# A change to a kernel

A Trainium2 kernel in raw Bass. Each change is traced through the code before it is run; then its result is given, and at the end why.

## The inputs

From the reference program:

~~~python
kernel_name = 'mk_adaln_d2_jaxref_r8_1eb60a'
~~~

The reference program's inputs, by name, type and shape:

~~~text
L0_attn_x: float32 [1, 2048, 128]
L0_attn_Wq: float32 [128, 128]
L0_attn_Wk: float32 [128, 128]
L0_attn_Wv: float32 [128, 128]
L0_attn_Wo: float32 [128, 128]
L0_attn_Wbet: float32 [128, 16]
L0_attn_Wf: float32 [128, 16]
L0_attn_norm_w: float32 [128]
L0_ffn_qw: float32 [128, 128]
L0_ffn_qb: float32 [128]
L0_ffn_kw: float32 [128, 32]
L0_ffn_kb: float32 [32]
L0_ffn_vw: float32 [128, 32]
L0_ffn_vb: float32 [32]
L0_ffn_ow: float32 [128, 128]
L0_ffn_ob: float32 [128]
L0_ffn_gate_w: float32 [128, 8]
L0_ffn_w1: float32 [8, 128, 256]
L0_ffn_w2: float32 [8, 256, 128]
L0_ffn_norm1_w: float32 [128]
L0_ffn_norm2_w: float32 [128]
L0_c: float32 [1, 128]
L0_wmod: float32 [128, 768]
L1_attn_Wq: float32 [8, 128, 128]
L1_attn_bq: float32 [8, 128]
L1_attn_Wk: float32 [8, 128, 128]
L1_attn_bk: float32 [8, 128]
L1_attn_Wv: float32 [8, 128, 128]
L1_attn_bv: float32 [8, 128]
L1_attn_Wo: float32 [8, 128, 128]
L1_attn_bo: float32 [8, 128]
L1_attn_ln1_s: float32 [8, 128]
L1_attn_ln1_b: float32 [8, 128]
L1_attn_Wf1: float32 [8, 128, 512]
L1_attn_bf1: float32 [8, 512]
L1_attn_Wf2: float32 [8, 512, 128]
L1_attn_bf2: float32 [8, 128]
L1_attn_ln2_s: float32 [8, 128]
L1_attn_ln2_b: float32 [8, 128]
L1_ffn_gate_w: float32 [8, 128]
L1_ffn_w1: float32 [8, 128, 352]
L1_ffn_w2: float32 [8, 352, 128]
L1_ffn_w3: float32 [8, 128, 352]
L1_c: float32 [1, 128]
L1_wmod: float32 [128, 768]
~~~

## The kernel

This version passes the check below. Parts that the changes do not touch are left out, as marked.

~~~python
import math
import struct
from contextlib import ExitStack
import concourse.bass as bass
from concourse import mybir
F32 = mybir.dt.float32
BF16 = mybir.dt.bfloat16
I32 = mybir.dt.int32
ALU = mybir.AluOpType
ACT = mybir.ActivationFunctionType
AX = mybir.AxisListType
P = 128
T = 2048
D = 128
NT = T // P
CH = 512
NC = T // CH
TPC = CH // P
H0, HD = 16, 8
NKV, REP = 4, 4
E0, F0 = 8, 256
CAP = int(1.25 * T * 2 / E0)
# ... lines 23 to 26 left out
        self.eng, self.sem, self.n = eng, sem, 0
    def link(self, ins):
        self.n += 1
        ins.then_inc(self.sem, 1)
        self.eng.wait_ge(self.sem, self.n)
# ... lines 32 to 34 left out
def build(nc, A, out):
    ctx = ExitStack()
    with ctx:
        def sb(name, shape, dt=F32, stack=ctx):
            return stack.enter_context(nc.sbuf_tensor(name, shape, dt))
        def sem(name):
            return ctx.enter_context(nc.semaphore(name))
        PS = ctx.enter_context(nc.psum_tensor("PS", [P, 8, CH], F32))
        X = sb("X", [P, NT, D])
        Y = sb("Y", [P, NT, D])
        XN = sb("XN", [P, NT, D])
        H = sb("H", [P, NT, D])
        HT = sb("HT", [P, T])
        ident = sb("ident", [P, P])
        st = sb("st", [P, NT, 6])
        ag = sb("ag", [P, NT, 2])
        vh = sb("vh", [P, NT])
        rs = sb("rs", [P, NT])
        mhalf = sb("mhalf", [P, NT])
        nm1 = sb("nm1", [P, NT])
        nb = sb("nb", [P, NT])
        modr = sb("modr", [P, 2, 6, D])
        modc = sb("modc", [P, 2, 6])
# ... lines 58 to 70 left out
        def norm_set(tag, **kw):
            s = {n: sem(f"s_{n}{tag}") for n in ("stat", "rstd", "normed", "normg", "turned", "feat", "tok") if n not in kw}
            s.update(kw)
            return s
        SM = norm_set("M")
        S4 = dict(SM, feat=sem("s_feat4"))
        def upto(k, c):
            return NC * k + c + 1
        def tiles(c):
            return range(TPC * c, TPC * c + TPC)
        def ts_(c):
            return slice(TPC * c, TPC * c + TPC)
        def cs(c):
            return slice(CH * c, CH * c + CH)
        def norm_stats(v, chain, S_, src, c, eps, rms):
            for t in tiles(c):
                last = v.bn_stats(st[:, t, :], src[:, t, :])
            chain.link(last)
            for t in tiles(c):
                last = v.bn_aggr(ag[:, t, :], st[:, t, :])
            chain.link(last)
            if rms:
                chain.link(v.tensor_tensor(vh[:, ts_(c)], ag[:, ts_(c), 0], ag[:, ts_(c), 0], ALU.mult))
                chain.link(v.tensor_tensor(vh[:, ts_(c)], vh[:, ts_(c)], ag[:, ts_(c), 1], ALU.add))
                v.tensor_scalar(vh[:, ts_(c)], vh[:, ts_(c)], eps, None, ALU.add).then_inc(S_["stat"], 1)
            else:
                v.tensor_scalar(vh[:, ts_(c)], ag[:, ts_(c), 1], eps, None, ALU.add).then_inc(S_["stat"], 1)
        def norm_rstd(g, chain, S_, k, c, rms):
            g.wait_ge(S_["stat"], upto(k, c))
            a = ts_(c)
            g.tensor_scalar(nm1[:, a], ag[:, a, 0], 0.0 if rms else -1.0, None, ALU.mult)
            chain.link(g.tensor_tensor(rs[:, a], vh[:, a], mhalf[:, a], ALU.pow))
            g.tensor_tensor(nb[:, a], nm1[:, a], rs[:, a], ALU.mult).then_inc(S_["rstd"], 1)
        def norm_pow(g, S_, k, c):
            g.wait_ge(S_["stat"], upto(k, c))
            g.tensor_tensor(rs[:, ts_(c)], vh[:, ts_(c)], mhalf[:, ts_(c)], ALU.pow).then_inc(S_["rstd"], 1)
        def v_norm_apply(v, S_, src, k, c):
            v.wait_ge(S_["rstd"], upto(k, c))
            for t in tiles(c):
                last = v.tensor_scalar(XN[:, t, :], src[:, t, :], ag[:, t, 0:1], rs[:, t:t + 1], ALU.subtract, ALU.mult)
            last.then_inc(S_["normed"], 1)
        def norm_apply(a, S_, src, k, c):
            a.wait_ge(S_["rstd"], upto(k, c))
            for t in tiles(c):
                last = a.activation(XN[:, t, :], src[:, t, :], ACT.Identity, scale=rs[:, t:t + 1],
                                    bias=nb[:, t:t + 1])
            last.then_inc(S_["normed"], 1)
        def norm_turn(pe, S_, k, c, free=None):
            pe.wait_ge(S_["normed"], upto(k, c))
            pe.sem_inc(S_["normg"], 1)
            if free:
                pe.wait_ge(*free)
            for j, t in enumerate(tiles(c)):
                last = pe.transpose(PS[:, 7, P * j:P * j + P], XN[:, t, :], ident[:, :])
            last.then_inc(S_["turned"], 1)
        def norm_feat(a, S_, k, c, scale, bias):
            a.wait_ge(S_["turned"], upto(k, c))
            return a.activation(HT[:, cs(c)], PS[:, 7, :], ACT.Identity, scale=scale, bias=bias).then_inc(S_["feat"], 1)
        def norm_tok(v, chain, S_, k, c, scale, bias):
            v.wait_ge(S_["normg"], upto(k, c))
            a = ts_(c)
            m = v.tensor_tensor(H[:, a, :], XN[:, a, :], scale.unsqueeze(1).to_broadcast([P, TPC, D]), ALU.mult)
            if bias is not None:
                chain.link(m)
                m = v.tensor_tensor(H[:, a, :], H[:, a, :], bias.unsqueeze(1).to_broadcast([P, TPC, D]), ALU.add)
            m.then_inc(S_["tok"], 1)
        norms_w = {n: sb("g_" + n, [P, w]) for n, w in (("n1r", D), ("n1c", 1), ("n2r", D))}
        gw = {n: sb("g_" + n, [P, w]) for n, w in
# ... lines 139 to 144 stand in the diff
        SELQ = sb("SELQ", [NKV * HD, 3, 2, P], BF16)
        SELK = sb("SELK", [P, 3, P], BF16)
        kf = sb("kf", [P, HD])
        kones = sb("kones", [P, 3])
        s_gw, s_sel, s_kone = sem("s_gw"), sem("s_sel"), sem("s_kone")
        a0 = ExitStack()
# ... lines 151 to 197 left out
        def hb(ap, x):
            return ap[:, HH * HD * x:HH * HD * (x + 1)].rearrange("p (h i) -> p i h", h=HH).unsqueeze(3).to_broadcast([P, HD, HH, SCOL])
        def sp_pre(sp):
            for c in range(NC):
                sp.dma_start(X[:, ts_(c), :], A["L0_attn_x"][0].rearrange("(p s) d -> p s d", p=P)[:, ts_(c), :]).then_inc(s_xc[c], 16)
# ... lines 203 to 215 left out
        def g_pre(g, chain):
            chain.link(g.memset(ident[:, :], 0.0))
# ... lines 218 to 221 left out
            g.memset(mhalf[:, :], -0.5)
            chain.link(g.memset(eps1[:, :], 1e-6))
            g.affine_select(out=ident[:, :], in_=ident[:, :], compare_op=ALU.not_equal, fill=1.0,
# ... lines 225 to 240 left out
        def pe_turn_x(pe, c):
            pe.wait_ge(SM["normed"], c + 1)
            pe.sem_inc(SM["normg"], 1)
            if c >= 2:
                pe.wait_ge(SM["feat"], c - 1)
            for j, t in enumerate(tiles(c)):
                last = pe.transpose(PS[:, 6 + c % 2, P * j:P * j + P], XN[:, t, :], ident[:, :])
            last.then_inc(SM["turned"], 1)
        def pe_qkv(pe, c):
            pe.wait_ge(s_w0, 7 * 16)
            pe.wait_ge(SM["feat"], c + 1)
            for s in tiles(c):
# ... lines 253 to 255 left out
                pe.matmul(PS[:, s % 4, 0:NQ + D], HT[:, P * s:P * s + P], WC[:, :], start=True, stop=True).then_inc(s_amm, 1)
# ... lines 257 to 268 left out
        def act_feat_x(a, c):
            a.wait_ge(SM["turned"], c + 1)
            a.wait_ge(s_modv, 1)
            a.activation(HT[:, cs(c)], PS[:, 6 + c % 2, :], ACT.Identity, scale=modc[:, 0, 1:2], bias=modc[:, 0, 0:1]).then_inc(SM["feat"], 1)
        def act_qkv(a, tokens):
            for s in tokens:
                a.wait_ge(s_amm, s + 1)
                a.activation(SG[:, s, :], PS[:, s % 4, 0:NQ], ACT.Sigmoid)
                a.activation(V0[:, s, :], PS[:, s % 4, NQ:NQ + D], ACT.Copy).then_inc(s_av, 1)
        def act_a0(a):
            norm_apply(a, SM, X, 0, 0)
            norm_apply(a, SM, X, 0, 1)
# ... lines 281 to 283 left out
            norm_apply(a, SM, X, 0, 2)
# ... lines 285 to 311 left out
        def v_pre(v, chain):
# ... lines 313 to 316 left out
            v.tensor_copy(scb[:, :], scol[:, 0:1].to_broadcast([P, P])).then_inc(s_sc, 1)
# ... lines 318 to 321 left out
            v.tensor_scalar(modc[:, 0, 1:2], COL[:, 0, 1:2], 1.0, None, ALU.add).then_inc(s_modv, 1)
# ... lines 323 to 352 left out
        def v_modcopy(v):
# ... lines 354 to 356 left out
            v.tensor_copy(modc[:, 1, :], COL[:, 1, :]).then_inc(s_modv, 1)
# ... lines 358 to 417 left out
        def act_o(a, s):
            a.wait_ge(s_red, hx(s, 1))
            a.activation(O[:, s, :, :], PS[:, 2 + s % 2, 0:H0 * SCOL], ACT.Copy).then_inc(s_ov, 1)
# ... lines 421 to 432 left out
        def pe_w(pe, s, x):
            pe.wait_ge(s_pr, hx(s, x))
            for i in range(HD):
                pe.matmul(PS[:, x, 0:HH * SCOL], ident[:, :], PR[:, i, heads(x), :].rearrange("p h c -> p (h c)"), start=i == 0, stop=False,
                          skip_group_check=True)
            pe.matmul(PS[:, x, 0:HH * SCOL].rearrange("p (h c) -> p h c", h=HH)[:, :, 0:HD], ident[:, :],
                      V0[:, s, HH * HD * x:HH * HD * (x + 1)].rearrange("p (h c) -> p h c", h=HH),
                      start=False, stop=True, skip_group_check=True).then_inc(s_w, 1)
# ... lines 441 to 489 left out
        def act_rep(a, i):
            a.wait_ge(s_state, hx(NT, 1))
            a.activation(*rep(i), ACT.Copy).then_inc(s_ra, 1)
        def v_rep(v, i):
            v.tensor_copy(*rep(i)).then_inc(s_repv, 1)
        def act_spread(a, k):
            a.wait_ge(s_rt, k + 1)
            a.wait_ge(s_qs, hx(NT - 2, 1))
            a.activation(big[:, CH * k:CH * k + CH], PS[:, 4 + k % 4, :], ACT.Copy).then_inc(s_ra, 1)
        def act_chain(a):
# ... lines 500 to 510 left out
            a.activation(S0t[:, 4:8, :, :].rearrange("p j h c -> p (j h c)"), PS[:, 1, :], ACT.Copy).then_inc(s_ra, 1)
# ... lines 512 to 533 left out
        def pe_corr(pe, s):
# ... lines 535 to 538 left out
            for j in range(HD):
                last = pe.matmul(o, ident[:, :], CP[s % 3][:, j, :, :].rearrange("p h c -> p (h c)"), start=False, stop=j == HD - 1,
                                 skip_group_check=True)
# ... lines 542 to 566 left out
        def act_sq(a, c):
            a.wait_ge(s_cs, TPC * (c + 1))
            a.activation(KN[:, ts_(c), :].rearrange("p t d -> p (t d)"), PS[:, 4 + c, :], ACT.Square).then_inc(s_sq, 1)
# ... lines 570 to 573 left out
        def act_ht(a, c):
            a.wait_ge(s_ot, c + 1)
            a.activation(HT[:, cs(c)], PS[:, c % 2, :], ACT.Copy).then_inc(s_otc, 1)
# ... lines 577 to 601 left out
        def v_scale(v, chain, c):
# ... lines 603 to 605 left out
            v.tensor_tensor(Y[:, ts_(c), :].rearrange("p s (h c) -> p (s h) c", h=H0),
                            PS[:, 4 + c, :].rearrange("p (g c) -> p g c", c=HD),
                            kn2[:, g].unsqueeze(2).to_broadcast([P, TPC * H0, HD]), ALU.mult).then_inc(s_on, 1)
# ... lines 609 to 695 left out
        def sp_gqa(sp):
            f = "L0_ffn_"
            for n in ("qw", "kw", "vw", "ow"):
                sp.dma_start(gw[n][:, :], A[f + n]).then_inc(s_gw, 16)
            for n, w in (("vb", "vb"), ("ob", "ob"), ("n1r", "norm1_w"), ("n2r", "norm2_w")):
                sp.dma_start(gw[n][:, :], A[f + w].partition_broadcast(P)).then_inc(s_gw, 16)
            sp.dma_start(gw["qb"][:, :], A[f + "qb"].rearrange("(p a) -> p a", a=1)).then_inc(s_gw, 16)
            for c in range(NC):
                sp.dma_start(gw["kb"][32 * c:32 * c + 32, :], A[f + "kb"].rearrange("(p a) -> p a", a=1)).then_inc(s_gw, 16)
            sp.dma_start(gate0[:, :], A["L0_ffn_gate_w"]).then_inc(R0["s_in"], 16)
            sp.dma_start(gw["n1c"][:, :], A[f + "norm1_w"].rearrange("(p a) -> p a", a=1)).then_inc(s_gw, 16)
# ... lines 707 to 717 left out
        def sp_stacks(sp):
            sp.wait_ge(s_ksp, 3)
            for n in range(3):
                for c in range(NC):
                    sp.dma_start(scr_k[n][:, cs(c)], KP[32 * c:32 * c + 32, n, :]).then_inc(s_scr, 16)
# ... lines 723 to 758 left out
        def g_gqa_pre(g, chain):
            chain.link(g.memset(VS[:, :, :, :], 0.0))
            g.tensor_copy(identb[:, :], ident[:, :]).then_inc(s_const2, 1)
# ... lines 762 to 767 left out
            for c in (2, 3):
                x = yq[:, cs(c)]
                g.wait_ge(s_qsp, QS_AT[c] + 1)
                g.tensor_tensor(x, x, QP[:, 0, cs(c)], ALU.subtract).then_inc(s_qsp, 1)
                g.wait_ge(s_qsp, QS_AT[c] + 3)
                g.tensor_tensor(QP[:, 2, cs(c)], x, QP[:, 1, cs(c)], ALU.subtract).then_inc(s_qsp, 1)
        ONES2 = float(struct.unpack("<f", struct.pack("<I", 0x3F803F80))[0])
        def pe_turn_q(pe, c):
            pe.wait_ge(SM["normed"], upto(1, c))
            pe.sem_inc(SM["normg"], 1)
            if c >= 2:
                pe.wait_ge(SM["feat"], upto(1, c - 2))
# ... lines 780 to 785 left out
        def pe_proj_q(pe, c):
            if c >= 2:
                pe.wait_ge(s_q32, c - 1)
            pe.matmul(PS[:, c % 2, :], gw["qw"][:, :], HT[:, cs(c)], start=True, stop=True).then_inc(s_b0q, 1)
# ... lines 790 to 793 left out
        def pe_qkv_g(pe, c):
            pe.wait_ge(SM["feat"], upto(1, c))
# ... lines 796 to 814 left out
        def act_stack(a, n):
            what, c, jj = STK[n]
            a.wait_ge(s_stk, n + 1)
            if what == "q":
                a.activation(QST[:, jj, cs(c)], PS[:, 2 + n % 2, :], ACT.Identity, bias=zero1[:, 0:1]).then_inc(s_stkc, 1)
            else:
                a.activation(KST[:, 0, cs(c)], PS[:, 2 + n % 2, :], ACT.Identity, bias=kones[:, 0:1]).then_inc(s_stkc, 1)
        def pe_gqa_pre(pe):
# ... lines 823 to 830 left out
            pe.wait_ge(SM["feat"], upto(1, 2))
            pe_proj_k(pe, 2)
            pe_proj_v(pe, 2)
            pe.wait_ge(SM["feat"], upto(1, 3))
# ... lines 835 to 843 left out
        def act_q32(a, c):
            a.wait_ge(s_b0q, c + 1)
            a.activation(yq[:, cs(c)], PS[:, c % 2, :], ACT.Identity, bias=gw["qb"][:, 0:1]).then_inc(s_q32, 1)
        def act_gqa_pre(a):
# ... lines 848 to 850 left out
            for c in range(NC):
                a.wait_ge(SM["turned"], upto(1, c))
                a.activation(HT[:, cs(c)], PS[:, 7 - 2 * (c % 2), :], ACT.Identity, scale=modc[:, 0, 4:5],
                             bias=modc[:, 0, 3:4]).then_inc(SM["feat"], 1)
# ... lines 855 to 859 left out
            a.activation(PV[:, :], PS[:, 4, :], ACT.Identity, bias=gw["kb"][:, 0:1]).then_inc(s_k32, 1)
# ... lines 861 to 876 left out
        def act_split_q(a, c):
# ... lines 878 to 880 left out
            a.activation(QP[:, 0, cs(c)], x, ACT.Copy).then_inc(s_qsp, 1)
            a.wait_ge(s_qsp, QS_AT[c] + 2)
            a.activation(QP[:, 1, cs(c)], x, ACT.Copy).then_inc(s_qsp, 1)
# ... lines 884 to 907 left out
        def pe_job(pe, job):
# ... lines 909 to 939 left out
            elif what == "turn_n":
                pe.wait_ge(SM["normed"], upto(2, u))
                pe.sem_inc(SM["normg"], 1)
# ... lines 943 to 946 left out
            elif what == "logits":
                pe.wait_ge(R0["s_in"], 16)
                pe.wait_ge(SM["feat"], upto(2, u))
# ... lines 950 to 956 left out
        def v_job(v, chain, job):
# ... lines 958 to 960 left out
            if what == "max":
# ... lines 962 to 967 left out
                else:
                    chain.link(r)
                    v.sem_inc(s_mfree, 1)
                    v.tensor_reduce(MM[:, :], MX[:, :, :, :, :].rearrange("p x j t k -> p (x j t) k"), AX.X, ALU.max).then_inc(s_mm, 1)
# ... lines 972 to 977 left out
            elif what == "turn_ao":
                if u == 0:
                    v.wait_ge(SM["tok"], NC)
                v.tensor_copy(AT[:, cs(u)], PS[:, b, :]).then_inc(s_atc, 1)
                v.wait_ge(s_atc, u + 1)
                v.sem_inc(s_mfree, 1)
            elif what == "ow":
# ... lines 985 to 991 left out
                if u != 0:
                    for c in ((0, 1) if u == 1 else (u,)):
                        v.wait_ge(SM["rstd"], upto(2, c))
                        v.tensor_tensor(XN[:, ts_(c), :], Y[:, ts_(c), :], rs[:, ts_(c)].unsqueeze(2).to_broadcast([P, TPC, D]),
                                        ALU.mult).then_inc(SM["normed"], 1)
            elif what == "turn_n":
                v.tensor_scalar(HT[:, cs(u)], PS[:, b, :], gw["n1c"][:, 0:1], None, ALU.mult).then_inc(SM["feat"], 1)
                v.wait_ge(SM["feat"], upto(2, u))
# ... lines 1000 to 1003 left out
            else:
# ... lines 1005 to 1008 left out
                v.tensor_tensor(ao, b7[:, :, :, 0:HD], RD[:, :, :].unsqueeze(3).to_broadcast([P, TPC, REP, HD]), ALU.mult).then_inc(s_ao, 1)
# ... lines 1010 to 1021 left out
        def sp_gqa_rows(sp):
            for u in range(NU):
                g, qc = u // NC, u % NC
                sp.wait_ge(s_nmp, u + 1)
                for a in range(3):
                    for x in range(2):
                        for jj in range(2):
                            at = 2 * 2 * TPC * a + 2 * TPC * x + TPC * jj
                            sp.dma_start(QST[64 * x + SK + a:64 * x + SK + a + 1, 2 * g + jj, cs(qc)].rearrange("r (t p) -> r t p", p=P),
# ... lines 1031 to 1033 left out
        def pe_values(pe, u, kt, half):
# ... lines 1035 to 1039 left out
            for j in range(REP):
                last = pe.matmul(PS[32 * j:32 * j + 32, 3, h], VS[:, kt, u // NC, :], PB[:, kt % 2, j, h],
                                 start=(kt == 0 and half == 0), stop=(kt == NT - 1 and half == 1),
                                 tile_position=(0, 32 * j), skip_group_check=True)
            if half:
                last.then_inc(s_pv, 1)
        def pe_gqa(pe):
            pe.wait_ge(s_vs, 1)
            for n, job in enumerate(first_jobs):
# ... lines 1049 to 1055 left out
            for u in range(NU):
                g, qc = u // NC, u % NC
                pe.wait_ge(s_row[u % 2], ROWS * (u // 2 + 1))
                for i in range(UM):
# ... lines 1060 to 1063 left out
                    for x in range(2):
                        r = slice(64 * x, 64 * x + SR)
                        pe.matmul(PS[:, (at + x) % 3, :], KST[r, g, P * kt:P * kt + P], QST[r, 2 * g + jj, cs(qc)],
# ... lines 1067 to 1078 left out
        AT = XN[:, :, :].rearrange("p s d -> p (s d)")
        def act_values(a, u):
# ... lines 1081 to 1083 left out
            a.activation(PV[:, :], PS[:, 3, :], ACT.Copy).then_inc(s_pvc, 1)
        def act_gqa(a):
            for u in range(NU):
                for kt in range(NT):
# ... lines 1088 to 1091 left out
                    for j in range(REP):
                        at = UI * u + REP * kt + j
                        a.wait_ge(s_qk, at + 1)
                        a.activation(PB[:, kt % 2, j, :], PS[:, at % 3, :], ACT.Exp, scale=HD ** -0.5).then_inc(s_exp, 1)
# ... lines 1096 to 1115 left out
        def bc(ap):
            return ap.unsqueeze(2).to_broadcast([P, NT, 8])
# ... lines 1118 to 1120 left out
        def v_top2(v, chain, r):
            L, t, m, k = r["L"], r["t"], r["m"], r["k"]
            for n, one in enumerate(("one", "two")):
# ... lines 1124 to 1128 left out
                chain.link(v.tensor_reduce(m[:, :], src[:, :, :], AX.X, ALU.max))
                chain.link(v.tensor_tensor(t[:, :, :], src[:, :, :], bc(m[:, :]), ALU.is_equal))
                chain.link(v.tensor_tensor(t[:, :, :], t[:, :, :], rank8[:, :].unsqueeze(1).to_broadcast([P, NT, 8]), ALU.mult))
                chain.link(v.tensor_reduce(k[:, :], t[:, :, :], AX.X, ALU.max))
                chain.link(v.tensor_tensor(r[one][:, :, :], t[:, :, :], bc(k[:, :]), ALU.is_equal))
        def pe_weights(pe, r):
            pe.wait_ge(r["s_w"], r["nth"])
            pe.transpose(PS[:, 5, 0:P], r["wt"][:, :, :].rearrange("p s e -> p (s e)"), ident[:, :]).then_inc(r["s_tr"], 1)
# ... lines 1137 to 1145 left out
        def weight_row(r, e):
            return r["scr"].rearrange("s e p -> e s p")[e].partition_broadcast(P)
        c0 = ExitStack()
        R0 = router("0", c0, E0, 1)
        W1 = sb("W1", [P, 2, F0], F32, c0)
        W2 = sb("W2", [P, 2, F0 // P, D], F32, c0)
# ... lines 1152 to 1159 stand in the diff
        s_h, s_g, s_hid, s_hfree = sem("s_h"), sem("s_g"), sem("s_hid"), sem("s_hfree")
        s_oc, s_ott, s_y = sem("s_oc"), sem("s_ott"), sem("s_y")
        M0 = F0 // P
        IT = NC * M0
        def g_rank(g, chain):
            for e in range(8):
                chain.link(g.memset(rank8[:, e:e + 1], float(8 - e)))
            chain.link(g.memset(below[:, :], 1.0))
            g.affine_select(out=below[:, :], in_=below[:, :], compare_op=ALU.is_ge, fill=0.0, base=-1,
                            pattern=[[1, P]], channel_multiplier=-1).then_inc(s_rk, 1)
# ... lines 1170 to 1172 left out
        def v_route0(v, chain, r):
            v.sem_inc(r["s_l"], 1)
            v.wait_ge(s_rk, 1)
# ... lines 1176 to 1187 left out
            chain.link(v.tensor_tensor(a[:, :, :], a[:, :, :], PS[:, 6, 0:8].unsqueeze(1).to_broadcast([P, NT, 8]), ALU.add))
# ... lines 1189 to 1191 left out
            chain.link(v.tensor_reduce(m[:, :], b[:, :, :], AX.X, ALU.add))
# ... lines 1193 to 1197 left out
        def pe_route0(pe, r):
            pe.wait_ge(r["s_cnt"], 1)
            pe.matmul(PS[:, 6, 0:8], below[:, :], r["two"][:, 0, :], start=True, stop=True).then_inc(r["s_cntd"], 1)
            for _ in range(3):
                pe.matmul(PS[:, 7, :], ident[:, :], HT[:, cs(0)], start=True, stop=True)
            pe_weights(pe, r)
        def sp_expert0(sp, e, k):
            sp.dma_start(W1[:, k, :], A["L0_ffn_w1"].rearrange("e d f -> d e f")[:, e, :] if isinstance(e, int)
                         else A["L0_ffn_w1"].rearrange("e d f -> d e f")[:, bass.ds(e, 1), :].rearrange("d e f -> d (e f)")).then_inc(s_ew[k], 16)
            w2 = A["L0_ffn_w2"].rearrange("e (m f) d -> f e m d", f=P)
            sp.dma_start(W2[:, k, :, :], w2[:, e, :, :] if isinstance(e, int)
                         else w2[:, bass.ds(e, 1), :, :].rearrange("f e m d -> f (e m) d")).then_inc(s_ew[k], 16)
# ... lines 1210 to 1213 left out
        def sp_moe0(sp, r):
# ... lines 1215 to 1218 left out
            with sp.Fori(0, E0 // 2 - 1) as i:
                for k in range(2):
                    sp.wait_ge(s_ewfree, k + 2)
                    sp_expert0(sp, i * 2 + (k + 2), k)
                    sp.wait_ge(s_sbfree, k + 1)
                    sp_row(sp, r, i * 2 + (k + 2), k)
                sp.sem_inc(s_ewfree, -2)
                sp.sem_inc(s_sbfree, -2)
        def pe_sums0(pe):
            for c in range(NC):
                pe.matmul(PS[:, c, :], ident[:, :], HT[:, cs(c)], start=True, stop=False, skip_group_check=True)
            pe.sem_inc(s_hfree, 4)
        def pe_row(pe, r):
            pe.wait_ge(r["s_pd"], r["nth"])
            for c in range(NC):
                for j, t in enumerate(tiles(c)):
                    last = pe.matmul(PS[:, 4 + c, P * j:P * j + P], ident[:, E0 * t:E0 * t + 1].to_broadcast([P, P]), r["wtT"][:, :],
# ... lines 1236 to 1238 left out
            return (NC + 1) * (r["nth"] - 1) + 1 + c + 1
        def act_row(a, r, B, c):
            a.wait_ge(r["s_tr"], row_at(r, c))
            a.activation(B[:, 0, ts_(c), :].rearrange("p t n -> p (t n)"), PS[:, 4 + c, :], ACT.Copy).then_inc(s_sb0[0], 4)
        def v_row(v, r, B, c):
            v.wait_ge(r["s_tr"], row_at(r, c))
# ... lines 1245 to 1279 stand in the diff
                    k, c = i // IT, i % IT // M0
                    if i % IT == 0:
                        v.wait_ge(s_sb0[k], 16)
                    v.wait_ge(s_g, i + 1)
                    v.tensor_tensor(HID[:, i % 4, :], HID[:, i % 4, :], SB[:, k, ts_(c), :].rearrange("p t n -> p (t n)"),
                                    ALU.mult).then_inc(s_hid, 1)
# ... lines 1286 to 1298 stand in the diff
        c0.close()
        d0 = ExitStack()
        G2B = sb("G2B", [P, CH], F32, d0)
        Y1, Y2 = sb("Y1", [P, CH], F32, d0), sb("Y2", [P, CH], F32, d0)
        N1, N2 = sb("N1", [P, TPC, D], F32, d0), sb("N2", [P, TPC, D], F32, d0)
        BS = sb("BS", [P, 2, TPC, 6], F32, d0)
# ... lines 1305 to 1333 left out
        def sp_block(sp, b):
            k = b % 2
            for j, w in enumerate(("Wk", "Wv", "Wq", "Wo")):
# ... lines 1337 to 1339 left out
            for j, w in enumerate(COLS):
# ... lines 1341 to 1352 left out
        def pe_in(pe, b, j, c, bank, done, *free):
            pe.wait_ge(*((s_bx2, NC * (b - 1) + c + 1) if b else (S4["feat"], c + 1)))
            for f in free:
                pe.wait_ge(*f)
            pe.matmul(PS[:, bank, :], WA[:, b % 2, j, :], HT[:, cs(c)], start=True, stop=True).then_inc(done, 1)
# ... lines 1358 to 1364 left out
        def pe_wo(pe, b, c):
            pe.wait_ge(s_vv, NC * b + c + 1)
            pe.matmul(PS[:, OBANK[c], :], WO2[:, :], Q1[:, cs(c)], start=True, stop=True).then_inc(s_wo, 1)
        def pe_turn(pe, bank, src, done):
            for j in range(TPC):
                x = pe.transpose(PS[:, bank, P * j:P * j + P], src[:, P * j:P * j + P], ident[:, :])
# ... lines 1371 to 1451 left out
        def pe_out1(pe, c):
# ... lines 1453 to 1455 left out
            for j in range(TPC):
                x = pe.transpose(PS[:, c % 3, P * j:P * j + P], HT[:, CH * c + P * j:CH * c + P * j + P], ident[:, :])
            x.then_inc(s_bxt, 1)
        def pe_turn1(pe, c):
            pe.wait_ge(SM["normed"], upto(5, c))
            if c >= 2:
                pe.wait_ge(SM["feat"], upto(5, c - 2))
            for j, t in enumerate(tiles(c)):
                x = pe.transpose(PS[:, 3 + c % 2, P * j:P * j + P], XN[:, t, :], ident[:, :])
            x.then_inc(SM["turned"], 1)
        def pe_logits1(pe, c):
            pe.wait_ge(R1["s_in"], 16 + 16 * E1)
            pe.wait_ge(SM["feat"], upto(5, c))
            for t in tiles(c):
                x = pe.matmul(PS[:, 5, E1 * t:E1 * t + E1], HT[:, P * t:P * t + P], gate1[:, :], start=True, stop=True)
            if c == NC - 1:
# ... lines 1472 to 1484 stand in the diff
            pe_v(pe, b, 2, (s_qe, n + 2))
            pe_v(pe, b, 3)
            for _ in range(WARM):
# ... lines 1488 to 1493 stand in the diff
            for b in range(NB):
                pe_body(pe, b)
        KGROUPS = (slice(0, 1), slice(1, 3), slice(3, 4))
        def act_k(a, b, g):
            c = KGROUPS[g]
            n = c.stop - c.start
# ... lines 1500 to 1503 left out
        def act_qe(a, b, c):
            a.wait_ge(s_q, NC * b + c + 1)
            return a.activation(Q1[:, cs(c)], PS[:, QBANK[c], :], ACT.Exp, bias=col(b, BQ))
# ... lines 1507 to 1509 left out
        def act_x2(a, b, c):
            n = NC * b + c
            a.wait_ge(s_u2, n + 1)
            if b == NB - 1:
                a.wait_ge(s_ga, 1)
            a.activation(HT[:, cs(c)], PS[:, 7, :], ACT.Identity, scale=col(b, C2), bias=col(b, B2)).then_inc(s_bx2, 1)
        def act_inputs(a, chain, b):
# ... lines 1517 to 1531 stand in the diff
            a.preload_act_table_set("natural_log")
            a.wait_ge(s_ks, b + 1)
            for h in range(2):
                a.wait_ge(s_p, n + 2 * h + 2)
                c = slice(2 * CH * h, 2 * CH * h + 2 * CH)
# ... lines 1537 to 1542 stand in the diff
            a.wait_ge(s_wo, NC * b + c + 1)
            a.wait_ge(s_bo, b + 1)
            a.activation(ZR[:, c, :], PS[:, OBANK[c], :], ACT.Gelu_apprx_tanh, bias=GB[:, 0:1]).then_inc(s_g1, 1)
        def act_x1(a, b, c):
            n = NC * b + c
            a.wait_ge(s_u1, n + 1)
            if n >= 2:
                a.wait_ge(s_y2, n - 1)
            a.activation(X1[:, n % 2, :], PS[:, 2, :], ACT.Identity, scale=col(b, C1), bias=col(b, B1)).then_inc(s_bx1, 1)
# ... lines 1552 to 1590 left out
        def act_feat1(a, c):
            a.wait_ge(SM["turned"], upto(5, c))
            a.activation(HT[:, cs(c)], PS[:, 3 + c % 2, :], ACT.Identity, scale=modc[:, 1, 4:5], bias=modc[:, 1, 3:4]).then_inc(SM["feat"], 1)
        def v_k(v, chain, b, g):
            c = KGROUPS[g]
            v.wait_ge(s_kr, NC * b + c.stop)
            chain.link(v.scalar_tensor_tensor(out=RK[:, c, :], in0=EK[:, c, :], scalar=1.0, in1=RK[:, c, :],
                                              op0=ALU.min, op1=ALU.add, accum_out=acc[:, 1, g:g + 1]))
        def v_kv(v, b, g):
            c = KGROUPS[g]
            v.wait_ge(s_v, NC * b + c.stop)
            return v.scalar_tensor_tensor(out=EK[:, c, :], in0=PS[:, VBANK[c.start]:VBANK[c.start] + c.stop - c.start, :],
                                          scalar=col(b, BV), in1=RK[:, c, :],
                                          op0=ALU.add, op1=ALU.mult, accum_out=acc[:, 0, g:g + 1])
        def v_p(v, chain, b, c):
            v.wait_ge(s_qe, NC * b + c + 1)
            chain.link(v.tensor_scalar(Q1[:, cs(c)], Q1[:, cs(c)], -1.0, 1.0, ALU.add, ALU.add))
            v.scalar_tensor_tensor(out=Q1[:, cs(c)], in0=ZR[:, c, :], scalar=1.0, in1=Q1[:, cs(c)],
                                   op0=ALU.add, op1=ALU.min).then_inc(s_p, 1)
        def v_inputs(v, chain, b):
# ... lines 1611 to 1621 left out
            v.tensor_reduce(KS[:, 1:2], acc[:, 1, :], AX.X, ALU.add).then_inc(s_ks, 1)
# ... lines 1623 to 1632 left out
            chain.link(v.tensor_reduce(KS[:, 0:1], acc[:, 0, :], AX.X, ALU.add))
# ... lines 1634 to 1637 left out
        def v_y1(v, b, c):
# ... lines 1639 to 1642 left out
            v.tensor_tensor(Y1[:, :], ZR[:, c, :], HT[:, cs(c)], ALU.add).then_inc(s_y1, 1)
# ... lines 1644 to 1652 left out
        def v_apply(v, side, bank, N, rstd, used, done, n):
            v.wait_ge(rstd, n + 1)
# ... lines 1655 to 1662 left out
        def v_body(v, chain, b):
# ... lines 1664 to 1668 left out
            for m in range(NC):
# ... lines 1670 to 1679 left out
                if b == NB - 1 and m == NC - 1:
# ... lines 1681 to 1683 left out
                    v_norm_apply(v, SM, X, 5, 0)
# ... lines 1685 to 1688 left out
        def v_blocks(v, chain):
            v_inputs(v, chain, 0)
            for b in range(NB):
                if b == NB - 1:
                    v.wait_ge(s_lw[b % 2], LW * (b // 2 + 1))
                    v.tensor_scalar(CL[:, b % 2, C2:B2 + 1], CL[:, b % 2, C2:B2 + 1], modc[:, 1, 2:3], None, ALU.mult).then_inc(s_ga, 1)
# ... lines 1695 to 1714 left out
        def g_blocks(g):
            def g1(n):
                g.wait_ge(s_ep1, n + 1)
                g.tensor_tensor(RR[:, 0, :], VE[:, 0, :], mhalf[:, 0:TPC], ALU.pow).then_inc(s_r1, 1)
            def g2(n):
                g.wait_ge(s_ep2, n + 1)
                g.tensor_tensor(RR[:, 1, :], VE[:, 1, :], mhalf[:, 0:TPC], ALU.pow).then_inc(s_r2, 1)
# ... lines 1722 to 1747 left out
        OT1 = sb("OT1", [P, T], F32, e0)
# ... lines 1749 to 1754 left out
        def v_route1(v, chain, r):
            v_logits(v, chain, r)
            chain.link(v.tensor_reduce(r["m"][:, :], r["L"][:, :, :], AX.X, ALU.max))
# ... lines 1758 to 1762 left out
            chain.link(v.tensor_reduce(r["m"][:, :], r["p"][:, :, :], AX.X, ALU.add))
# ... lines 1764 to 1770 left out
        def sp_expert1(sp, e, k):
# ... lines 1772 to 1775 left out
            sp.dma_start(G1[:, k, :], of("w1")).then_inc(s_ew[k], 16)
            sp.dma_start(G3[:, k, :], of("w3")).then_inc(s_ew[k], 16)
            sp.dma_start(G2[:, k, 0:full // P, :], w2[0:full].rearrange("(m f) d -> f m d", f=P)).then_inc(s_ew[k], 16)
            sp.dma_start(G2[0:F1 - full, k, M1 - 1, :], w2[full:F1]).then_inc(s_ew[k], 16)
# ... lines 1780 to 1782 left out
        def sp_moe1(sp):
# ... lines 1784 to 1787 left out
            with sp.Fori(0, E1 // 2 - 1) as i:
# ... lines 1789 to 1795 left out
        def g_moe1(g, chain):
            with g.Fori(0, E1 // 2):
                n = chain.n
                for k in range(2):
                    g.wait_ge(s_sb0[k], 16)
                    for c in range(NC):
                        i = NC * k + c
                        g.wait_ge(s_xsfree, i + 1)
                        chain.link(g.tensor_tensor(XS[:, c % 2, :], HT[:, cs(c)],
                                                   SB1[:, k, ts_(c), :].rearrange("p t n -> p (t n)"), ALU.mult))
# ... lines 1806 to 1811 left out
        def pe_sums1(pe):
            pe.wait_ge(s_zero, 1)
            for c in range(NC):
                pe.matmul(PS[:, c, :], ident[:, :], zero[:, :], start=True, stop=False, skip_group_check=True)
            pe.sem_inc(s_xsfree, 2)
        def pe_moe1(pe):
            pe.wait_ge(s_sb0[0], 4 * NC)
            with pe.Fori(0, E1 // 2):
                for i in range(2 * IT1 + 2):
                    if i < 2 * IT1:
                        k, c, (f, w) = i // IT1, i % IT1 // M1, HTILES[i % M1]
                        if i % IT1 == 0:
                            pe.wait_ge(s_ew[k], EW1)
                        if i % M1 == 0:
                            pe.wait_ge(s_xs, i // M1 + 1)
                        if i >= 2:
                            pe.wait_ge(s_hid, i - 1)
                        b = 4 + 2 * (i % 2)
                        pe.matmul(PS[0:w, b, :], G1[:, k, f:f + w], XS[:, c % 2, :], start=True, stop=True).then_inc(s_h, 1)
                        last = pe.matmul(PS[0:w, b + 1, :], G3[:, k, f:f + w], XS[:, c % 2, :], start=True, stop=True)
                        last.then_inc(s_z3, 1)
                    if i >= 2:
# ... lines 1834 to 1836 left out
                        pe.wait_ge(s_hid, o + 1)
                        if m == M1 - 1:
                            pe.sem_inc(s_xsfree, 1)
                        pe.matmul(PS[:, c, :], G2[0:w, k, m, :], HG[0:w, o % 4, :], start=False, stop=False,
                                  skip_group_check=True).then_inc(s_hfree, 1)
                for s in s_ew:
                    pe.sem_inc(s, -EW1)
                pe.sem_inc(s_xs, -2 * NC)
                pe.sem_inc(s_hid, -2 * IT1)
        def act_moe1(a):
            with a.Fori(0, E1 // 2):
                for i in range(2 * IT1):
                    w = HTILES[i % M1][1]
                    a.wait_ge(s_h, i + 1)
                    a.wait_ge(s_hfree, i + 1)
                    if i in (3, IT1 + 3):
                        a.sem_inc(s_gwfree, 1)
                    a.activation(HG[0:w, i % 4, :], PS[0:w, 4 + 2 * (i % 2), :], ACT.Silu).then_inc(s_g, 1)
                a.sem_inc(s_h, -2 * IT1)
                a.sem_inc(s_hfree, -2 * IT1)
        def v_moe1(v):
            with v.Fori(0, E1 // 2):
                for i in range(2 * IT1):
                    w = HTILES[i % M1][1]
                    v.wait_ge(s_g, i + 1)
                    v.wait_ge(s_z3, i + 1)
                    v.tensor_tensor(HG[0:w, i % 4, :], HG[0:w, i % 4, :], PS[0:w, 5 + 2 * (i % 2), :], ALU.mult).then_inc(s_hid, 1)
                v.sem_inc(s_g, -2 * IT1)
                v.sem_inc(s_z3, -2 * IT1)
        def v_last(v):
            for c in range(NC):
                v.wait_ge(s_ott, NC + c + 1)
                v.tensor_tensor(X[:, ts_(c), :], X[:, ts_(c), :], PS[:, 4 + c, :].rearrange("p (t d) -> p t d", t=TPC),
                                ALU.add).then_inc(s_y, 1)
# ... lines 1871 to 1873 left out
        def _(sp):
# ... lines 1875 to 1877 left out
            sp_gqa_rows(sp)
            for b in range(2):
                sp_block(sp, b)
            sp.wait_ge(s_src, NC)
            sp_moe0(sp, R0)
            sp_blocks(sp)
# ... lines 1884 to 1890 stand in the diff
        def _(g):
            chain = Chain(g, ch_g)
            g_pre(g, chain)
            for c in range(NC):
                norm_rstd(g, chain, SM, 0, c, False)
            g_zero(g, chain)
# ... lines 1897 to 1899 left out
            for c in range(NC):
                norm_rstd(g, chain, SM, 1, c, False)
            g.wait_ge(SM["rstd"], 2 * NC)
            g.wait_ge(s_x1, NC)
            g_gqa_pre(g, chain)
            for c in range(NC):
                norm_tok(g, chain, SM, 1, c, modr[:, 0, 4, :], modr[:, 0, 3, :])
            g.wait_ge(s_const2, 1)
            g_rank(g, chain)
            g_neg(g, chain)
# ... lines 1910 to 1918 stand in the diff
            g.wait_ge(SM["feat"], 6 * NC)
            g_moe1(g, chain)
        @block.scalar
        def _(a):
            act_pre(a)
            act_a0(a)
            act_out(a)
            a.wait_ge(s_mod, 1)
            act_gqa_pre(a)
            act_gqa(a)
            act_route0(a, R0)
# ... lines 1930 to 1947 stand in the diff
            pe_chain(pe)
            pe.wait_ge(s_mod, 1)
            pe_out(pe)
            pe_gqa_pre(pe)
            pe_gqa(pe)
            pe_sums0(pe)
# ... lines 1954 to 1972 stand in the diff
            v_pre(v, chain)
            v_kones(v, chain)
            v_a0(v, chain)
            v_chain(v, chain)
            v.wait_ge(s_mod, 1)
            v_out(v, chain)
            v_gqa_pre(v, chain)
            v_gqa(v, chain)
# ... lines 1981 to 2001 stand in the diff
                v_row(v, R1, SB1, c)
            v_moe1(v)
            v_last(v)
NAMES = [
    "L0_attn_x", "L0_attn_Wq", "L0_attn_Wk", "L0_attn_Wv", "L0_attn_Wo", "L0_attn_Wbet", "L0_attn_Wf", "L0_attn_norm_w",
    "L0_ffn_qw", "L0_ffn_qb", "L0_ffn_kw", "L0_ffn_kb", "L0_ffn_vw", "L0_ffn_vb", "L0_ffn_ow", "L0_ffn_ob",
# ... lines 2008 to 2026 left out
~~~

## The check

Each version is built for the chip and then run in the instruction-level simulator with its race detector on. The run must end, and the outputs must be finite and agree with the reference within bounds. A version can fail by a data race, a semaphore race, a deadlock, NaN or inf, wrong values, a read of memory that it has not written, or a refusal by the build. The simulator fills memory that was never written with NaN and refuses most reads of bytes that still belong to an earlier tile.

## Change 1, to the kernel above

~~~diff
--- before.py
+++ after.py
@@ -139,6 +139,7 @@
               (("qw", D), ("kw", NKV * HD), ("vw", NKV * HD), ("ow", D), ("vb", NKV * HD), ("ob", D), ("qb", 1), ("kb", 1))}
         gw.update(norms_w)
         gate0 = sb("gate0", [P, E0])
+        n2g = sb("n2g", [P, D])
         gate1 = sb("gate1", [P, E1])
         logit0 = sb("logit0", [P, NT, E0])
         TERMS = ((0, 0), (0, 1), (1, 0), (1, 1), (0, 2), (2, 0), (1, 2))
@@ -1152,8 +1153,7 @@
         SB = sb("SB", [P, 2, NT, P], F32, c0)
         HID = sb("HID", [P, 4, CH], F32, c0)
         OT = sb("OT", [P, T], F32, c0)
-        n2g = sb("n2g", [P, D], F32, c0)
-        s_rk, s_x2 = sem("s_rk"), sem("s_x2")
+        s_rk, s_sq3, s_rs3, s_x2 = sem("s_rk"), sem("s_sq3"), sem("s_rs3"), sem("s_x2")
         s_ewfree, s_sbfree = sem("s_ewfree"), sem("s_sbfree")
         s_ew = [sem(f"s_ew{k}") for k in range(2)]
         s_sb0 = [sem(f"s_sb{k}") for k in range(2)]
@@ -1245,35 +1245,86 @@
             v.tensor_copy(B[:, 0, ts_(c), :].rearrange("p t n -> p (t n)"), PS[:, 4 + c, :]).then_inc(s_sb0[0], 4)
         def pe_moe0(pe):
             pe.wait_ge(s_sb0[0], 4 * NC)
-            with pe.Fori(0, E0 // 2):
-                for i in range(2 * IT + 3):
-                    if i < 2 * IT:
-                        k, c, m = i // IT, i % IT // M0, i % M0
-                        if i % IT == 0:
-                            pe.wait_ge(s_ew[k], 32)
-                        if i >= 4:
-                            pe.wait_ge(s_hid, i - 3)
-                        pe.matmul(PS[:, 4 + i % 4, :], W1[:, k, P * m:P * m + P], HT[:, cs(c)], start=True, stop=True).then_inc(s_h, 1)
-                    if i >= 3:
-                        o = i - 3
-                        k, c, m = o // IT, o % IT // M0, o % M0
-                        pe.wait_ge(s_hid, o + 1)
-                        if o % IT == IT - 1:
-                            pe.sem_inc(s_sbfree, 1)
-                        pe.matmul(PS[:, c, :], W2[:, k, m, :], HID[:, o % 4, :], start=False, stop=False, skip_group_check=True).then_inc(s_hfree, 1)
-                for s in s_ew:
-                    pe.sem_inc(s, -32)
-                pe.sem_inc(s_hid, -2 * IT)
+            with pe.Fori(0, E0 // 2 - 1):
+                pe_pair0(pe, {})
+            pe_pair0(pe, {IT + 5: 0, IT + 7: 1, 2 * IT + 1: 2, 2 * IT + 2: 3})
+        def pe_pair0(pe, out_at):
+            for i in range(2 * IT + 3):
+                if i < 2 * IT:
+                    k, c, m = i // IT, i % IT // M0, i % M0
+                    if i % IT == 0:
+                        pe.wait_ge(s_ew[k], 32)
+                    if i >= 4:
+                        pe.wait_ge(s_hid, i - 3)
+                    pe.matmul(PS[:, 4 + i % 4, :], W1[:, k, P * m:P * m + P], HT[:, cs(c)], start=True, stop=True).then_inc(s_h, 1)
+                if i >= 3:
+                    o = i - 3
+                    k, c, m = o // IT, o % IT // M0, o % M0
+                    pe.wait_ge(s_hid, o + 1)
+                    if o % IT == IT - 1:
+                        pe.sem_inc(s_sbfree, 1)
+                    pe.matmul(PS[:, c, :], W2[:, k, m, :], HID[:, o % 4, :], start=False, stop=False, skip_group_check=True).then_inc(s_hfree, 1)
+                if i in out_at:
+                    pe_back0(pe, out_at[i])
+            for s in s_ew:
+                pe.sem_inc(s, -32)
+            pe.sem_inc(s_hid, -2 * IT)
+        BACK0 = (0, 1, 2, 6)
+        def pe_back0(pe, c):
+            pe.wait_ge(s_oc, c + 1)
+            for j, t in enumerate(tiles(c)):
+                last = pe.transpose(PS[:, BACK0[c], P * j:P * j + P], OT[:, P * t:P * t + P], ident[:, :])
+            last.then_inc(s_ott, 1)
         def act_moe0(a):
-            with a.Fori(0, E0 // 2):
+            with a.Fori(0, E0 // 2 - 1):
                 for i in range(2 * IT):
-                    a.wait_ge(s_h, i + 1)
-                    a.wait_ge(s_hfree, i + 1)
-                    if i in (3, IT + 3):
-                        a.sem_inc(s_ewfree, 1)
-                    a.activation(HID[:, i % 4, :], PS[:, 4 + i % 4, :], ACT.Gelu).then_inc(s_g, 1)
+                    act_gelu0(a, i)
                 a.sem_inc(s_h, -2 * IT)
                 a.sem_inc(s_hfree, -2 * IT)
+            for i in range(2 * IT):
+                act_gelu0(a, i)
+                if i == IT + 4:
+                    act_sum0(a, 0)
+                if i == IT + 6:
+                    act_sum0(a, 1)
+            act_sq0(a, 0)
+            act_sum0(a, 2)
+            act_sq0(a, 1)
+            act_sum0(a, 3)
+            act_sq0(a, 2)
+            act_sq0(a, 3)
+            a.sem_inc(s_h, -2 * IT)
+            a.sem_inc(s_hfree, -2 * IT)
+        def act_gelu0(a, i):
+            a.wait_ge(s_h, i + 1)
+            a.wait_ge(s_hfree, i + 1)
+            if i in (3, IT + 3):
+                a.sem_inc(s_ewfree, 1)
+            a.activation(HID[:, i % 4, :], PS[:, 4 + i % 4, :], ACT.Gelu).then_inc(s_g, 1)
+        def act_sum0(a, c):
+            a.wait_ge(s_hfree, 4 + IT + M0 * (c + 1))
+            a.activation(OT[:, cs(c)], PS[:, c, :], ACT.Copy).then_inc(s_oc, 1)
+        def act_sq0(a, c):
+            a.wait_ge(s_ott, c + 1)
+            for j, t in enumerate(tiles(c)):
+                last = a.activation(OT[:, P * t:P * t + P], PS[:, BACK0[c], P * j:P * j + P], ACT.Square, accum_out=vh[:, t:t + 1])
+            last.then_inc(s_sq3, 1)
+        def v_moe0_out(v, chain):
+            def x2(c):
+                v.wait_ge(s_rs3, c + 1)
+                for j, t in enumerate(tiles(c)):
+                    last = v.scalar_tensor_tensor(out=XN[:, t, :], in0=PS[:, BACK0[c], P * j:P * j + P], scalar=rs[:, t:t + 1], in1=n2g[:, :],
+                                                  op0=ALU.mult, op1=ALU.mult)
+                chain.link(last)
+                chain.link(v.tensor_tensor(X[:, ts_(c), :], X[:, ts_(c), :], XN[:, ts_(c), :], ALU.add))
+                norm_stats(v, chain, S4, X, c, 1e-5, False)
+            v.sem_inc(SM["stat"], NC)
+            v.sem_inc(SM["normed"], NC)
+            x2(0)
+            for c in range(1, NC):
+                x2(c)
+                v_norm_apply(v, S4, X, 4, c - 1)
+            v_norm_apply(v, S4, X, 4, NC - 1)
         def v_moe0(v):
             with v.Fori(0, E0 // 2):
                 for i in range(2 * IT):
@@ -1286,13 +1337,13 @@
                 for s in s_sb0:
                     v.sem_inc(s, -16)
                 v.sem_inc(s_g, -2 * IT)
-        def pe_back(pe, n, OT):
+        def pe_back(pe, OT):
             for c in range(NC):
-                pe.wait_ge(s_oc, NC * n + c + 1)
+                pe.wait_ge(s_oc, NC + c + 1)
                 for j, t in enumerate(tiles(c)):
                     last = pe.transpose(PS[:, 4 + c, P * j:P * j + P], OT[:, P * t:P * t + P], ident[:, :])
                 last.then_inc(s_ott, 1)
-        def act_back(a, n, OT, hfree, scale):
+        def act_back(a, OT, hfree, scale):
             a.wait_ge(hfree, 4)
             for c in range(NC):
                 a.activation(OT[:, cs(c)], PS[:, c, :], ACT.Identity, scale=scale).then_inc(s_oc, 1)
@@ -1472,13 +1523,19 @@
                 x.then_inc(R1["s_mm"], 1)
         def pe_inputs(pe, b):
             n = NC * b
+            if b == 0:
+                norm_turn(pe, S4, 4, 1, (S4["feat"], 1))
             pe_q(pe, b, 1)
             pe_k(pe, b, 1)
+            if b == 0:
+                norm_turn(pe, S4, 4, 2, (S4["feat"], 2))
             pe_k(pe, b, 2)
             pe_v(pe, b, 0, *([(s_g2, n)] if b else []))
             pe_q(pe, b, 2, (s_qe, n + 1))
             if b:
                 pe_u2(pe, n - 1)
+            if b == 0:
+                norm_turn(pe, S4, 4, 3, (S4["feat"], 3))
             pe_v(pe, b, 1, (s_kr, n + 1))
             pe_k(pe, b, 3, (s_kr, n + 3))
             pe_q(pe, b, 3, (s_kr, n + 3))
@@ -1488,6 +1545,7 @@
                 pe.matmul(PS[:, 7, :], WA[:, b % 2, 0, :], HT[:, cs(0)], start=True, stop=True)
         def pe_blocks(pe):
             pe.wait_ge(s_lw[0], LW)
+            norm_turn(pe, S4, 4, 0)
             pe_q(pe, 0, 0)
             pe_k(pe, 0, 0)
             pe_inputs(pe, 0)
@@ -1517,15 +1575,22 @@
             n = NC * b
             a.preload_act_table_set("exp_and_others")
             if b == 0:
+                act_feat4(a, 0)
                 act_qr(a, b, 0)
             act_qe(a, b, 0).then_inc(s_qe, 1)
             act_k(a, b, 0)
+            if b == 0:
+                act_feat4(a, 1)
             act_qe(a, b, 1)
             act_qr(a, b, 1).then_inc(s_qe, 1)
+            if b == 0:
+                act_feat4(a, 2)
             act_k(a, b, 1)
             if b:
                 act_x2(a, b - 1, NC - 1)
             act_qe(a, b, 2)
+            if b == 0:
+                act_feat4(a, 3)
             act_k(a, b, 2)
             act_qr(a, b, 2).then_inc(s_qe, 1)
             act_qe(a, b, 3).then_inc(s_qe, 1)
@@ -1537,6 +1602,8 @@
                 last = a.activation(Q1[:, c], Q1[:, c], ACT.Ln, scale=KS[:, 1:2], bias=tiny1[:, 0:1])
             chain.link(last)
             a.preload_act_table_set("gelu_apprx_tanh_and_others")
+        def act_feat4(a, c):
+            norm_feat(a, S4, 4, c, modc[:, 1, 1:2], modc[:, 1, 0:1])
         def act_v(a, b, c):
             a.activation(Q1[:, cs(c)], Q1[:, cs(c)], ACT.Tanh, scale=0.5, bias=lnz1[:, 0:1]).then_inc(s_vv, 1)
         def act_g1(a, b, c):
@@ -1884,7 +1951,7 @@
             sp.wait_ge(s_x3, NC)
             sp_moe1(sp)
             for c in range(NC):
-                sp.wait_ge(s_y, NC + c + 1)
+                sp.wait_ge(s_y, c + 1)
                 sp.dma_start(out[0].rearrange("(p s) d -> p s d", p=P)[:, ts_(c), :], X[:, ts_(c), :]).then_inc(s_done, 16)
             sp.wait_ge(s_done, 16 * NC)
         @block.gpsimd
@@ -1910,9 +1977,15 @@
             for c in range(NC):
                 norm_rstd(g, chain, SM, 2, c, True)
             for c in range(NC):
-                norm_rstd(g, chain, SM, 3, c, True)
-            for c in range(NC):
-                norm_rstd(g, chain, S4, 4, c, False)
+                g.wait_ge(s_sq3, c + 1)
+                if c == 0:
+                    g.sem_inc(SM["rstd"], NC)
+                a = ts_(c)
+                chain.link(g.tensor_scalar(vh[:, a], vh[:, a], 1.0 / D, 1e-6, ALU.mult, ALU.add))
+                g.tensor_tensor(rs[:, a], vh[:, a], mhalf[:, a], ALU.pow).then_inc(s_rs3, 1)
+                if c:
+                    norm_pow(g, S4, 4, c - 1)
+            norm_pow(g, S4, 4, NC - 1)
             g_blocks(g)
             g.wait_ge(s_x3, NC)
             g.memset(zero[:, :], 0.0).then_inc(s_zero, 1)
@@ -1930,18 +2003,12 @@
             for c in (0, 2):
                 act_row(a, R0, SB, c)
             act_moe0(a)
-            act_back(a, 0, OT, s_hfree, 1.0)
-            for c in range(NC):
-                norm_apply(a, SM, Y, 3, c)
-            for c in range(NC):
-                norm_apply(a, S4, X, 4, c)
-                norm_feat(a, S4, 4, c, modc[:, 1, 1:2], modc[:, 1, 0:1])
             act_blocks(a, Chain(a, ch_a))
             act_route1(a, R1)
             for c in (0, 2):
                 act_row(a, R1, SB1, c)
             act_moe1(a)
-            act_back(a, 1, OT1, s_hfree, modc[:, 1, 5:6])
+            act_back(a, OT1, s_hfree, modc[:, 1, 5:6])
         @block.tensor
         def _(pe):
             pe_a0(pe)
@@ -1954,19 +2021,14 @@
             pe_route0(pe, R0)
             pe_row(pe, R0)
             pe_moe0(pe)
-            pe_back(pe, 0, OT)
-            pe.wait_ge(SM["normed"], 4 * NC)
-            pe.sem_inc(SM["normg"], NC)
             pe.sem_inc(SM["turned"], NC)
-            for c in range(NC):
-                norm_turn(pe, S4, 4, c, (S4["feat"], c) if c else (s_y, NC))
             pe.sem_inc(SM["feat"], 2 * NC)
             pe_blocks(pe)
             pe_sums1(pe)
             pe_weights(pe, R1)
             pe_row(pe, R1)
             pe_moe1(pe)
-            pe_back(pe, 1, OT1)
+            pe_back(pe, OT1)
         @block.vector
         def _(v):
             chain = Chain(v, ch_v)
@@ -1981,21 +2043,9 @@
             v_route0(v, chain, R0)
             for c in (1, 3):
                 v_row(v, R0, SB, c)
+            chain.link(v.tensor_tensor(n2g[:, :], modr[:, 0, 5, :], gw["n2r"][:, :], ALU.mult))
             v_moe0(v)
-            v.tensor_tensor(n2g[:, :], modr[:, 0, 5, :], gw["n2r"][:, :], ALU.mult)
-            for c in range(NC):
-                v.wait_ge(s_ott, c + 1)
-                chain.link(v.tensor_copy(Y[:, ts_(c), :], PS[:, 4 + c, :].rearrange("p (t d) -> p t d", t=TPC)))
-                v.sem_inc(s_y, 1)
-            for c in range(NC):
-                norm_stats(v, chain, SM, Y, c, 1e-6, True)
-            for c in range(NC):
-                v.wait_ge(SM["normed"], 3 * NC + c + 1)
-                chain.link(v.tensor_tensor(XN[:, ts_(c), :], XN[:, ts_(c), :], n2g[:, :].unsqueeze(1).to_broadcast([P, TPC, D]), ALU.mult))
-                v.tensor_tensor(X[:, ts_(c), :], X[:, ts_(c), :], XN[:, ts_(c), :], ALU.add).then_inc(s_x2, 1)
-            v.wait_ge(s_x2, NC)
-            for c in range(NC):
-                norm_stats(v, chain, S4, X, c, 1e-5, False)
+            v_moe0_out(v, chain)
             v_blocks(v, chain)
             v_route1(v, chain, R1)
             for c in (1, 3):
~~~

### Trace

1. The hunks, in order.
- `n2g` [P, D] moves from stack `c0` to `ctx`.
- New semaphores `s_sq3`, `s_rs3`.
- `pe_moe0` and `act_moe0` run `E0 // 2 - 1` = 3 loop trips plus one peeled pair.
- New `pe_back0` (transposes of `OT` into banks `BACK0 = (0, 1, 2, 6)`), `act_sum0`, `act_sq0` (`accum_out=vh`) and `v_moe0_out`. Touched: `s_oc`, `s_ott`, `s_hfree`, `XN`, `X`, `rs`.
- `pe_back` and `act_back` lose `n`.
- `norm_turn(S4, 4, c)` moves into `pe_blocks` and `pe_inputs` (bank 7); `act_feat4` moves into `act_inputs`.
- The output wait on `s_y` becomes `c + 1`.
- The GpSimd norm loops 3 and 4 are replaced.
- The old ScalarE, PE and VectorE tails are removed; the `n2g` write moves before `v_moe0`.

2. Constants: NC = 4, M0 = 2, IT = 8, 16 items per pair. `pe_sums0` adds 4 to `s_hfree`, and each loop trip adds and removes 16. In the peeled pair W2 matmul `o` therefore brings `s_hfree` to 5 + o.

3. Does `act_sum0` read a finished sum? It waits for `4 + IT + M0 * (c + 1)` = 14, 16, 18, 20, that is o = 9, 11, 13, 15. The last matmul into bank c has k = 1, m = 1, so o = 8 + 2c + 1 = 9, 11, 13, 15. The counts agree, and the increment sits on the matmul itself.

4. Can PE and ScalarE block each other?
- `act_sum0(0)` follows gelu 12 and needs o = 9, issued at PE step i = 12 after `s_hid >= 10`. `pe_back0(0)` comes at i = 13.
- `act_sum0(1)` follows gelu 14 and needs o = 11 (i = 14). `pe_back0(1)` comes at i = 15, after the W1 matmul that gelu 15 needs.
- `act_sq0(0)` needs `s_ott >= 1`, given at i = 13.
- Sum 2 needs o = 13 (i = 16), with `pe_back0(2)` at i = 17. Sum 3 needs o = 15 (i = 18), with `pe_back0(3)` at i = 18.
Every producer is issued before the wait that depends on it, so no cycle forms.

5. Are the transpose banks free? Banks 0, 1 and 2 are rewritten after `pe.wait_ge(s_oc, c + 1)`, which the copy out of that bank raises. Bank 6 was last read by gelu 14 (14 % 4 = 2). Before `pe_back0(3)`, step i = 18 runs `pe.wait_ge(s_hid, o + 1)` = 16, which follows `s_g >= 16`. That line closes it.

6. `act_sq0` overwrites `OT` tiles that the copy wrote and the transposes read. `a.wait_ge(s_ott, c + 1)` is raised by the last transpose, behind `s_oc`. The Trainium skill, page "TensorE: Matmul & The Clock Gate", states that matmuls complete in program order, so the earlier three transposes are done. ScalarE may read PSUM, and `vh[:, t:t + 1]` is an fp32 SBUF column. Earlier GpSimd reads of `vh` (round 2) lie behind `SM["rstd"]`, `normed`, `feat`, the logits and routing, all upstream of `s_h`.

7. The same bank is read by ScalarE (`act_sq0`) and VectorE (`x2`). `x2(c)` waits for `s_rs3 >= c + 1`, which follows `g.wait_ge(s_sq3, c + 1)`, so the two reads never overlap. `scalar_tensor_tensor` has one PSUM tensor input, which is legal. `n2g` is written under `chain.link` before `v_moe0`. `modr` is covered by `v.wait_ge(s_mod, 1)`, and the load of `n2r` is waited on in lines left out.

8. `vh` and `rs` are shared by round 3 and round 4, per slice.
- GpSimd scales `vh[a]` under a link, then the pow raises `s_rs3`.
- `norm_stats` rewrites `vh[a]` after `v.wait_ge(s_rs3, c + 1)`.
- `norm_pow` rewrites `rs[a]` after `S_["stat"] >= upto(4, c)`, which follows the linked reads in `x2`.
- `v_norm_apply` writes `XN[c - 1]` after the linked add that read it, and `ag[c - 1]` is not touched by `x2(c)`.
- GpSimd order is rs3(0), rs3(1), pow4(0), and so on. VectorE's `x2(1)` needs only rs3(1). No cycle.
Values: sum of squares / 128 + 1e-6 equals mean² + var + eps.

9. Counter arithmetic. `stat` is 12, plus `v.sem_inc(SM["stat"], NC)` gives 16, and round 4 gives 17 to 20 = `upto(4, c)`. `normed` runs the same way. `rstd` goes 12, 16, then 17 to 20. `turned` gets +4 from PE, then 17 to 20. `s_y` has lost its four early increments, matching `c + 1`. `s_oc` and `s_ott` reach 4, matching `NC + c + 1`. `normg` ends 4 lower; the printed waits on it are for round 1.

10. Are the bulk increments ordered against earlier waits on the same semaphores?
- GpSimd's `rstd` bump follows `s_sq3 >= 1`, long after VectorE's waits for 9 to 12.
- VectorE's `stat` bump follows `v_moe0`. GpSimd's waits for 9 to 12 preceded its `rstd` increments, which VectorE waited on.
- The `normed` bump follows PE's "turn_n" waits through the `s_h`, `s_g` chain.
No earlier wait can be met by a bump. Later waits need 17 or more, which no bump reaches alone.

11. The final `a.sem_inc(s_hfree, -2 * IT)` follows ScalarE's own wait for 20, so it leaves 4, where the old form could run ahead of three matmuls. `a.sem_inc(s_h, -16)` follows the wait for 16. `pe.sem_inc(s_hid, -16)` follows the wait for 16.

12. Waits lost with the removed blocks.
- `(s_y, NC)` freed bank 7 for `norm_turn(0)`. Bank 7 now was last read by gelu 15, covered by step 5's wait.
- `act_feat4(0)` overwrites `HT[:, cs(0)]` after `turned >= 17`, behind all W1 matmuls.
- Banks 1, 2 and 6 are read by `x2(1..3)` while block 0 starts. `pe_q(0, 0)` waits for `S4["feat"] >= 1`, behind `normed >= 17`, which `v_norm_apply(0)` raises after `x2(1)`. Banks 0 and 1 are then free.
- Bank 2 is free after `norm_turn(1)` (`normed >= 18`), and bank 6 after `norm_turn(2)` (`normed >= 19`).
So chunk 0's q and k matmuls must avoid banks 2 and 6, and chunk 1's must avoid bank 6. `QBANK`, the k banks and `pe_q`/`pe_k` are left out.

13. Stack `d0` reuses the bytes of `c0`. `v_blocks` follows `v_moe0_out` on VectorE. ScalarE's first `act_blocks` writes follow PE waits behind `x2(1)`, while `act_sq0(3)` writes `OT` with no ScalarE wait on `s_sq3`. A path exists from `normed >= 19`, after `x2(3)`. Which `d0` tiles overlay `OT` is in lines left out.

14. Interleaving in block 0: `act_feat4(1)` needs turn 1, which needs `feat >= 1`. `act_qe(1)` follows `pe_q(1)`. Turn 2 needs `feat >= 2` and precedes `pe_k(2)`. `act_feat4(2)` precedes `act_k(1)`, which needs chunk 2. Turn 3 precedes PE's `s_kr` waits and follows `s_qe >= 1`, given early. `act_qe(2)` needs `pe_q(2)`, issued before turn 3. No printed wait closes a cycle.

15. Weighing: the printed lines show consistent counts, no cycle and no unordered access. The riskiest new access is the transpose into bank 6, closed by `pe.wait_ge(s_hid, o + 1)`; its read is closed by `v.wait_ge(s_rs3, c + 1)`. The open points are the block-0 banks and the `d0` overlay, which rest on omitted lines and would show as a data race. The version is expected to pass.

Verdict before the run: it passes the check (chance of passing: 62 in 100).

### Result

The version passed the check. It also gave the right result on a Trainium2 chip.

## Why change 1 passed

A near version failed with a semaphore race:

~~~text
SemaphoreRace: DVE (I-16764) waits for semaphore $119 s_rstdM >= 12, which can be met by Pool (I-1142) (incremented it to 12) and also by Pool (I-1143) (incremented it to 16): on hardware the wait may pass after either.
~~~

From that version to this one:

~~~diff
--- before.py
+++ after.py
@@ -140,4 +140,5 @@
         gw.update(norms_w)
         gate0 = sb("gate0", [P, E0])
+        n2g = sb("n2g", [P, D])
         gate1 = sb("gate1", [P, E1])
         logit0 = sb("logit0", [P, NT, E0])
@@ -1153,5 +1154,4 @@
         HID = sb("HID", [P, 4, CH], F32, c0)
         OT = sb("OT", [P, T], F32, c0)
-        n2g = sb("n2g", [P, D], F32, c0)
         s_rk, s_sq3, s_rs3, s_x2 = sem("s_rk"), sem("s_sq3"), sem("s_rs3"), sem("s_x2")
         s_ewfree, s_sbfree = sem("s_ewfree"), sem("s_sbfree")
@@ -1977,7 +1977,8 @@
             for c in range(NC):
                 norm_rstd(g, chain, SM, 2, c, True)
-            g.sem_inc(SM["rstd"], NC)
             for c in range(NC):
                 g.wait_ge(s_sq3, c + 1)
+                if c == 0:
+                    g.sem_inc(SM["rstd"], NC)
                 a = ts_(c)
                 chain.link(g.tensor_scalar(vh[:, a], vh[:, a], 1.0 / D, 1e-6, ALU.mult, ALU.add))
~~~

The weak spot is the bulk increment `g.sem_inc(SM["rstd"], NC)`, which replaces the four increments of the removed round 3 and lifts the count from 12 to 16. VectorE's round-2 wait `v.wait_ge(SM["rstd"], upto(2, c))` needs 12 at c = 3 (4·2 + 3 + 1).

The rule comes from the message: an increment that a wait does not count, but that can meet it in place of a counted one, must be ordered after the wait or after the increments that the wait counts. In the near version the bump directly followed the round-2 `norm_rstd` loop. The message names I-1142 (to 12) and I-1143 (to 16) against the wait I-16764. By the counts these are the last round-2 `nb` multiply (to 12), the bump (12 to 16) and the wait above.

The Trainium skill, page "PSUM — Partial Sum Buffer", states that a sequencer instruction such as a semaphore op waits only for earlier instructions to be dispatched. On a chip the bump could therefore land before the last round-2 increment, and the wait for 12 could pass early (not run).

The passing version issues the bump after `g.wait_ge(s_sq3, c + 1)` at c = 0. `s_sq3` follows `s_ott`, `s_oc`, `s_hfree` ≥ 14 and PE's wait on `s_hid`, which `v_moe0` raises. VectorE issues `v_moe0` after `v_gqa`, so it has already passed its wait for 12. The diff does not touch that VectorE wait, and its other difference, the move of `n2g`, touches no semaphore, so only the bump's position protects the wait.

The trace in hindsight. Step 10 decided it: the `rstd` bump follows `s_sq3 >= 1`, after VectorE's waits for 9 to 12.

Step 11 miscounts at "three matmuls": the old form's last wait, `s_hfree >= 16`, is met at o = 11, which leaves four W2 matmuls (o = 12 to 15). Step 14 is true as written, since turn 3 comes after `pe_q(pe, b, 2, (s_qe, n + 1))`, but it omits turn 3's own wait, `S4["feat"] >= 3`. `act_feat4(2)` meets it, so no cycle forms.

Steps 7 (the `n2r` load), 12 (block-0 q and k banks) and 13 (`d0` over `OT`) rested on left-out lines. The run reported no race at any of them, and the chip run gave the right result.

To carry over. When a removed round is replaced by a bare `sem_inc` that keeps later thresholds aligned, list every earlier wait on that semaphore. Check that the bump sits behind a wait or an explicit drain that proves either that those waits have already passed or that the increments they count have landed; following the previous increment on the same engine is not enough when that increment sits on a compute instruction.
